# A change to a kernel

A Trainium2 kernel in raw Bass. Each change is traced through the code before it is run; then its result is given, and at the end why.

## The inputs

From the reference program:

~~~python
kernel_name = 'mk_decoder_postln_d1_seqx_r8_1c3205'
~~~

The reference program's inputs, by name, type and shape:

~~~text
x: float32 [4, 256, 256]
ctx_512: float32 [4, 256, 64]
L0_attn_W_qkv: float32 [256, 768]
L0_attn_W_out: float32 [256, 256]
L0_attn_b_out: float32 [256]
L0_xattn_Wq: float32 [64, 64]
L0_xattn_Wk: float32 [64, 64]
L0_xattn_gamma_raw: float32 []
L0_ffn_gate_w: float32 [8, 256]
L0_ffn_w_gate: float32 [8, 128, 256]
L0_ffn_w_up: float32 [8, 128, 256]
L0_ffn_w_down: float32 [8, 256, 128]
L0_ffn_sh_gate: float32 [256, 256]
L0_ffn_sh_up: float32 [256, 256]
L0_ffn_sh_down: float32 [256, 256]
L0_ffn_se_gate_w: float32 [1, 256]
~~~

## The kernel

This version passes the check below. Parts that the changes do not touch are left out, as marked.

~~~python
from contextlib import ExitStack
import concourse.bass as bass
from concourse import mybir
F32 = mybir.dt.float32
BF16 = mybir.dt.bfloat16
I32 = mybir.dt.int32
U32 = mybir.dt.uint32
ALU = mybir.AluOpType
ACT = mybir.ActivationFunctionType
AX = mybir.AxisListType
P = 128
FP8_MAX = 448.0
LN_EPS = 1e-5
TOP_K_RATIO = 0.3
E4M3_LEAST_NORMAL = 2.0 ** -6
E4M3_ROUNDER = 1.5 * 2.0 ** 20
EXPONENT_BITS = 0x7F800000
LOWEST = -3.0e38
def decoder_layer(nc, x, ctx_512, W_qkv, W_out, b_out, Wq, Wk, gamma_raw, gate_w, w_gate, w_up, w_down,
                  sh_gate, sh_up, sh_down, se_gate_w, out):
    B, S, C = x.shape
    TOK = B * S
    NT = TOK // P
    QT = S // P
    KC = C // P
    NH = 16
    HD = C // NH
    HG = P // HD
    D = ctx_512.shape[2]
    SIM_HEADS = 4
    SIM_SCALE = 1.0 / ((D // SIM_HEADS) ** 0.5 * SIM_HEADS)
    TOPK = max(1, int(S * TOP_K_RATIO))
    ROUNDS = (TOPK + 7) // 8
    NE, HM, _ = w_gate.shape
    HS = sh_gate.shape[0]
    NS = HS // P
    NF = NE + NS
    NW = NE + 1
    SLOT = 32
    NG = NH // 4
    ER = 8
    NSF = KC * QT * HG // 2
    assert HM == P and QT == 2 and KC == 2 and D == 64
    es = ExitStack()
    with es:
        def sb(name, shape, dt=F32):
            return es.enter_context(nc.sbuf_tensor(name, shape, dt))
        def sem(name):
            return es.enter_context(nc.semaphore(name))
# ... lines 50 to 65 left out
        ones = sb("ones", [P, P])
        headmask = sb("headmask", [P, HG])
        sel = sb("sel", [P, NH, P], BF16)
        iota = sb("iota", [P, NE])
        halfneg = sb("halfneg", [P, QT])
# ... lines 71 to 90 left out
        cexp = sb("cexp", [P, 1])
        qs = sb("qs", [P, 3, 2 * S])
        qm = sb("qm", [P, 3, 2 * S])
        k8 = sb("k8", [P, KC, S], BF16)
        q8 = sb("q8", [P, 2, KC, S], BF16)
        kmask = sb("kmask", [P, 2, NH, S], BF16)
        v8 = sb("v8", [P, 2, QT, NH, SLOT])
        negm = sb("negm", [P, QT, NH])
        mparts = sb("mparts", [P, QT, P], BF16)
        mT = sb("mT", [P, 2, S], BF16)
        expo = place_gu[:, 0:ER * QT * S].rearrange("p (h t s) -> p h t s", h=ER, t=QT)
        avT = place_qkv[:, 0:NG * S].rearrange("p (g s) -> p g s", g=NG)
        rsum = sb("rsum", [P, QT, NH])
        attn = place_qkv[:, NG * S:NG * S + QT * C].rearrange("p (t c) -> p t c", t=QT)
        aT = sb("aT", [P, KC, S])
# ... lines 106 to 135 left out
        comb_dram = nc.dram_tensor("comb_dram", (B, NW, S), F32, kind="Internal").ap()
        bank = {n: es.enter_context(nc.psum_tensor(n, [P, 512], F32))
                for n in ("SA0", "SA1", "ST0", "ST1", "AV0", "AV1", "MG", "MU")}
        filled = {n: sem("filled_" + n) for n in bank}
        emptied = {n: sem("emptied_" + n) for n in bank}
        place, count = {}, {n: 0 for n in bank}
        def plan(key, name):
            place[key] = (name, count[name])
            count[name] += 1
# ... lines 145 to 148 left out
        for kind in range(2):
# ... lines 150 to 152 left out
            plan(("sim", b), ("SA1", "ST0")[b % 2])
        for n in range(4):
            plan(("xt", n), four[n])
        for n in range(8):
            plan(("qk", n), four[n % 4])
        for n in range(4):
            plan(("v", n), four[n])
        plan(("mx", 0), "ST1")
        plan(("mx", 1), "ST1")
        NWT = 3 * KC * NF // 4
        for n in range(NWT):
            plan(("wt", n), four[n % 4])
        plan(("gw",), "AV0")
        for b in range(B):
            for i in range(NSF):
                plan(("s", b, i), ("SA0", "SA1")[i % 2])
            plan(("mT", b), "SA0")
            for h in range(NH):
                plan(("st", b, h), ("ST0", "ST1")[h % 2])
        for b in range(B + 1):
            if b == 0:
                plan(("at", 0), "MG")
            if b < B:
                for i in range(2):
                    plan(("av", b, i), ("AV0", "AV1")[i])
                for t in range(QT):
                    plan(("avt", b, t), ("AV0", "AV1")[t])
                plan(("aT", b), "AV0")
                plan(("op", b), "AV1")
            if b > 0:
                for f in range(NF // 2):
                    plan(("g", b - 1, f), "MG")
                    plan(("u", b - 1, f), "MU")
                plan(("y", b - 1), "MG")
            if b + 1 < B:
                plan(("at", b + 1), "AV0")
            if b < B:
                plan(("x2t", b), "MU")
                plan(("rt", b), "AV0")
                plan(("cT", b), "AV1")
        def begin_fill(pe, key):
            name, n = place[key]
            if n:
                pe.wait_ge(emptied[name], n)
            return bank[name]
        def end_fill(ins, key):
            ins.then_inc(filled[place[key][0]], 1)
        def full(eng, key):
            name, n = place[key]
            eng.wait_ge(filled[name], n + 1)
            return bank[name]
        def release(ins, key):
            ins.then_inc(emptied[place[key][0]], 1)
        def read_out(eng, key):
            name, n = place[key]
            eng.wait_ge(emptied[name], n + 1)
        ld_ctx, ld_wc, ld_wqkv, ld_small = sem("ld_ctx"), sem("ld_wc"), sem("ld_wqkv"), sem("ld_small")
        ld_x = [sem(f"ld_x{i}") for i in range(2)]
        ld_wg, ld_wu, ld_wd, ld_gw, ld_wout = sem("ld_wg"), sem("ld_wu"), sem("ld_wd"), sem("ld_gw"), sem("ld_wout")
        const_step, consts = sem("const_step"), sem("consts")
        bias_added = sem("bias_added")
        gate_exp = sem("gamma_exp")
        tanh_done, topk_step, adj_done = sem("tanh_done"), sem("topk_step"), sem("adj_done")
        amax_done, gmax_done = sem("amax_done"), sem("gmax_done")
        scales_done = sem("scales_done")
        scaled, expbits, rounder = sem("scaled"), sem("expbits"), sem("rounder")
        q8_done, k8_done, km_done, v_step = sem("q8_done"), sem("k8_done"), sem("kmask_done"), sem("v_step")
        mparts_done = sem("mparts_done")
        av_half = sem("av_half")
        attn_done = sem("attn_done")
        mv_s = [sem(f"mean_var{i}_done") for i in range(3)]
        ve_s = [sem(f"var_eps{i}_done") for i in range(3)]
        rstd_s = [sem(f"rstd{i}_done") for i in range(3)]
        x2_done = sem("x2_done")
        rarg_done, rexp_done, comb_done = sem("router_arg_done"), sem("router_exp_done"), sem("comb_done")
        comb_written, cb_done = sem("comb_written"), sem("cb_done")
        silu_done, hid_done = sem("silu_done"), sem("hid_done")
        yo_done, out_done = sem("yo_done"), [sem(f"out_done{i}") for i in range(2)]
        dve_step = sem("dve_step")
        NP2 = NF // 2
        block = es.enter_context(nc.Block())
        @block.sync
        def _(sp):
            sp.dma_start(ctx_sb[:], ctx_512.rearrange("b (t p) d -> p (b t) d", p=P)).then_inc(ld_ctx, 16)
            sp.dma_start(wc_sb[:, 0, :], Wq).then_inc(ld_wc, 16)
            sp.dma_start(wc_sb[:, 1, :], Wk).then_inc(ld_wc, 16)
            xv = x.rearrange("b (t p) c -> p (b t) c", p=P)
            sp.dma_start(x_sb[:, 0:NT // 2, :], xv[:, 0:NT // 2, :]).then_inc(ld_x[0], 16)
            sp.dma_start(wqkv[:], W_qkv.rearrange("(k p) f -> p k f", p=P)).then_inc(ld_wqkv, 16)
            sp.dma_start(x_sb[:, NT // 2:NT, :], xv[:, NT // 2:NT, :]).then_inc(ld_x[1], 16)
            sp.dma_start(graw[:], gamma_raw.rearrange("(a c) -> a c", a=1).broadcast_to((P, 1))).then_inc(ld_small, 16)
            sp.dma_start(bout[:], b_out.rearrange("(a c) -> a c", a=1).broadcast_to((P, C))).then_inc(ld_small, 16)
            sp.dma_start(wg_nat[:, 0:NE, :], w_gate.rearrange("e h c -> h e c")).then_inc(ld_wg, 16)
            sp.dma_start(wg_nat[:, NE:NF, :], sh_gate.rearrange("(s h) c -> h s c", h=P)).then_inc(ld_wg, 16)
            sp.dma_start(wu_nat[:, 0:NE, :], w_up.rearrange("e h c -> h e c")).then_inc(ld_wu, 16)
            sp.dma_start(wu_nat[:, NE:NF, :], sh_up.rearrange("(s h) c -> h s c", h=P)).then_inc(ld_wu, 16)
            for k in range(KC):
                sp.dma_start(wd_nat[:, k, 0:NE, :], w_down[:, k * P:(k + 1) * P, :].rearrange("e c h -> c e h")).then_inc(ld_wd, 16)
                sp.dma_start(wd_nat[:, k, NE:NF, :], sh_down[k * P:(k + 1) * P, :].rearrange("c (s h) -> c s h", h=P)).then_inc(ld_wd, 16)
            sp.dma_start(gw_nat[0:NE, :], gate_w).then_inc(ld_gw, 16)
            sp.dma_start(gw_nat[NE:NW, :], se_gate_w).then_inc(ld_gw, 16)
            sp.dma_start(wout[:], W_out.rearrange("(k p) o -> p k o", p=P)).then_inc(ld_wout, 16)
            for b in range(B + 1):
                if b >= 1:
                    sp.wait_ge(yo_done, QT * b)
                    sp.dma_start(out[b - 1].rearrange("(t p) c -> p t c", p=P), yo[:, (b - 1) % 2]).then_inc(out_done[(b - 1) % 2], 16)
                if b < B:
                    read_out(sp, ("cT", b))
                    sp.dma_start(comb_dram[b], combT[:]).then_inc(comb_written, 16)
                    sp.wait_ge(comb_written, 16 * (b + 1))
                    if b >= 1:
                        sp.wait_ge(hid_done, NP2 * b)
                    sp.dma_start(cb[:, :, :], comb_dram[b:b + 1].broadcast_to((P, NW, S))).then_inc(cb_done, 16)
            for i in range(2):
                sp.wait_ge(out_done[i], 16 * (B // 2))
            sp.wait_ge(cb_done, 16 * B)
        @block.gpsimd
        def _(pool):
            pool.memset(ident[:], 0.0).then_inc(const_step, 1)
            pool.memset(wcT[:], 0.0).then_inc(consts, 1)
            pool.memset(ctxT, 0.0).then_inc(consts, 1)
            pool.wait_ge(const_step, 1)
            pool.affine_select(out=ident[:], in_=ident[:], compare_op=ALU.not_equal, fill=1.0, base=0,
                               pattern=[[-1, P]], channel_multiplier=1).then_inc(consts, 1)
            pool.memset(identb[:], 0.0).then_inc(const_step, 1)
            pool.memset(headmask[:], 1.0).then_inc(const_step, 1)
            pool.memset(sel[:], 0.0).then_inc(const_step, 1)
            pool.wait_ge(const_step, 4)
            pool.affine_select(out=identb[:], in_=identb[:], compare_op=ALU.not_equal, fill=1.0, base=0,
                               pattern=[[-1, P]], channel_multiplier=1).then_inc(consts, 1)
            pool.affine_select(out=headmask[:], in_=headmask[:], compare_op=ALU.is_ge, fill=0.0, base=0,
                               pattern=[[-HD, HG]], channel_multiplier=1).then_inc(const_step, 1)
            pool.affine_select(out=sel[:], in_=sel[:], compare_op=ALU.not_equal, fill=1.0, base=0,
                               pattern=[[-1, NH], [0, P]], channel_multiplier=1).then_inc(const_step, 1)
            pool.wait_ge(const_step, 6)
            pool.affine_select(out=headmask[:], in_=headmask[:], compare_op=ALU.is_ge, fill=0.0, base=HD - 1,
                               pattern=[[HD, HG]], channel_multiplier=-1).then_inc(consts, 1)
            pool.affine_select(out=sel[:], in_=sel[:], compare_op=ALU.not_equal, fill=1.0, base=-NH,
                               pattern=[[-1, NH], [0, P]], channel_multiplier=1).then_inc(consts, 1)
            pool.memset(ones[:], 1.0).then_inc(consts, 1)
            pool.memset(v8[:], 1.0).then_inc(consts, 1)
            pool.memset(mparts[:], 0.0).then_inc(consts, 1)
            pool.memset(halfneg[:], -0.5).then_inc(const_step, 1)
            pool.wait_ge(consts, 9)
            pool.wait_ge(const_step, 7)
            def quantize(b):
                for kind in range(3):
                    pool.wait_ge(expbits, 3 * b + kind + 1)
                    pool.tensor_scalar(qm[:, kind, :], qm[:, kind, :], E4M3_LEAST_NORMAL, E4M3_ROUNDER,
                                       ALU.max, ALU.mult).then_inc(rounder if kind < 2 else v_step, 1)
                pool.wait_ge(k8_done, b + 1)
                if b >= 2:
                    full(pool, ("st", b - 2, NH - 1))
                for h in range(NH):
                    pool.tensor_scalar(kmask[:, b % 2, h, :], k8[:, h // HG, :], headmask[:, h % HG:h % HG + 1], None,
                                       ALU.mult).then_inc(km_done, 1)
                pool.wait_ge(v_step, 3 * b + 1)
                pool.tensor_tensor(qs[:, 2, :], qs[:, 2, :], qm[:, 2, :], ALU.add).then_inc(v_step, 1)
                pool.wait_ge(v_step, 3 * b + 2)
                if b >= 2:
                    full(pool, ("av", b - 2, 1))
                pool.tensor_tensor(v8[:, b % 2, :, :, 0:HD], qs[:, 2, :].rearrange("p (t h d) -> p t h d", t=QT, h=NH),
                                   qm[:, 2, :].rearrange("p (t h d) -> p t h d", t=QT, h=NH),
                                   ALU.subtract).then_inc(v_step, 1)
            def inv_std(i, n):
                pool.wait_ge(mv_s[i], QT * (n + 1))
                pool.tensor_scalar(vare[:, i, :], mv[:, i, :, 1], LN_EPS, None, ALU.add).then_inc(ve_s[i], 1)
                pool.wait_ge(ve_s[i], n + 1)
                pool.tensor_tensor(rstd[:, i, :], vare[:, i, :], halfneg[:], ALU.pow).then_inc(rstd_s[i], 1)
            def weigh_hidden(b):
                pool.wait_ge(cb_done, 16 * (b + 1))
                if b >= 1:
                    full(pool, ("y", b - 1))
                for f in range(NP2):
                    n = b * NP2 + f
                    read_out(pool, ("u", b, f))
                    for i in range(2):
                        e = min(2 * f + i, NE)
                        ins = pool.tensor_tensor(hid[:, 2 * f + i, :], hid1[:, n % 2, i, :], cb[:, e, :], ALU.mult)
                    ins.then_inc(hid_done, 1)
            quantize(0)
            pool.wait_ge(ld_small, 32)
            for n in range(4):
                full(pool, ("xt", n))
            for t in range(NT):
                pool.tensor_tensor(x_sb[:, t, :], x_sb[:, t, :], bout[:], ALU.add).then_inc(bias_added, 1)
            for b in range(B + 1):
                if b + 1 < B:
                    quantize(b + 1)
                if b < B:
                    inv_std(0, b)
                    inv_std(1, b)
                if b > 0:
                    weigh_hidden(b - 1)
                    inv_std(2, b - 1)
        @block.scalar
        def _(act):
            act.wait_ge(consts, 2)
            src = full(act, ("cw",))
            release(act.copy(wcT[0:D, :, 0:D], src[0:D, 0:2 * D].rearrange("p (k d) -> p k d", k=2)), ("cw",))
            for hf in range(2):
                src = full(act, ("ct", hf))
                release(act.copy(ctxT[0:D, hf * 512:(hf + 1) * 512], src[0:D, :]), ("ct", hf))
            for kind in range(2):
                for hf in range(2):
                    src = full(act, ("cq", kind, hf))
                    release(act.copy(qkcT[:, kind, hf * 512:(hf + 1) * 512], src[:, :]), ("cq", kind, hf))
            for b in range(B):
                src = full(act, ("sim", b))
                release(act.mul(sim[:, QT * b:QT * (b + 1), :], src[:, :].rearrange("p (t s) -> p t s", t=QT), SIM_SCALE), ("sim", b))
            act.wait_ge(ld_small, 32)
            act.activation(gam[:, 0:1], graw[:, :], ACT.Exp, scale=-1.0).then_inc(gate_exp, 1)
            def tanh_sim(b):
                read_out(act, ("sim", b))
                if b >= 1:
                    act.wait_ge(adj_done, QT * b)
                act.activation(sig[:, :, :], sim[:, QT * b:QT * (b + 1), :], ACT.Tanh, scale=0.5).then_inc(tanh_done, 1)
            for n in (0, 2):
                src = full(act, ("xt", n))
                release(act.copy(xT[:, n % 2, (n // 2) * 512:(n // 2 + 1) * 512], src[:, :]), ("xt", n))
            tanh_sim(0)
            for n in range(8):
                hf, kind, g = n // 4, (n // 2) % 2, n % 2
                src = full(act, ("qk", n))
                release(act.copy(qkraw[:, kind, g, hf * 512:(hf + 1) * 512], src[:, :]), ("qk", n))
            for n in range(4):
                src = full(act, ("v", n))
                release(act.copy(vraw[:, 2 * n:2 * n + 2, :], src[:, :].rearrange("p (t c) -> p t c", t=2)), ("v", n))
            def scale_qkv(b):
                act.wait_ge(scales_done, 3)
                for kind in range(3):
                    if b >= 1:
                        act.wait_ge((q8_done, k8_done, v_step)[kind], b if kind < 2 else 3 * b)
                    src = qkraw[:, kind, :, b * S:(b + 1) * S] if kind < 2 else vraw[:, QT * b:QT * (b + 1), :]
                    act.activation(qs[:, kind, :].rearrange("p (t s) -> p t s", t=2), src, ACT.Copy,
                                   scale=inv3[:, kind:kind + 1]).then_inc(scaled, 1)
            scale_qkv(0)
            for n in range(NWT):
                src = full(act, ("wt", n))
                dst = (place_t[:, 0:KC * NF * P], place_t[:, KC * NF * P:2 * KC * NF * P],
                       wdT[:].rearrange("p f c -> p (f c)"))[n // (NWT // 3)]
                m = n % (NWT // 3)
                release(act.copy(dst[:, m * 512:(m + 1) * 512], src[:, :]), ("wt", n))
            src = full(act, ("gw",))
            release(act.copy(gwT[:, :, :], src[:, 0:KC * 16].rearrange("p (k n) -> p k n", k=KC)[:, :, 0:NW]), ("gw",))
            def exponentials(b):
                for h in range(NH):
                    src = full(act, ("st", b, h))
                    grp = (b * NH + h) // 4 - ER // 4
                    if grp >= 0 and grp % 2 == 0:
                        act.wait_ge(av_half, grp // 2 + 1)
                    elif grp >= 0:
                        full(act, ("av", grp // NG, grp % NG // 2))
                    release(act.activation(expo[:, h % ER, :, :], src[:, :].rearrange("p (t s) -> p t s", t=QT), ACT.Exp,
                                           scale=cexp[:, 0:1]), ("st", b, h))
                    if h == NH // 2 + 3:
                        attended(b, 0)
                attended(b, 1)
            def attended(b, i):
                src = full(act, ("av", b, i))
                if b >= 1 and i == 0:
                    full(act, ("avt", b - 1, QT - 1))
                release(act.copy(avT[:, 2 * i:2 * i + 2, :], src[:, :].rearrange("p (g s) -> p g s", g=2)), ("av", b, i))
            for b in range(B + 1):
                if b + 1 < B:
                    scale_qkv(b + 1)
                if b < B:
                    exponentials(b)
                    src = full(act, ("aT", b))
                    if b >= 1:
                        full(act, ("op", b - 1))
                    release(act.copy(aT[:, :, :], src[:, :].rearrange("p (k s) -> p k s", k=KC)), ("aT", b))
                if b + 1 < B:
                    tanh_sim(b + 1)
                if b > 0:
                    for f in range(NP2):
                        n = (b - 1) * NP2 + f
                        src = full(act, ("g", b - 1, f))
                        if n >= 2:
                            read_out(act, ("u", (n - 2) // NP2, (n - 2) % NP2))
                        release(act.activation(silu[:, n % 2, :, :], src[:, :].rearrange("p (f s) -> p f s", f=2),
                                               ACT.Silu), ("g", b - 1, f))
                if b < B:
                    src = full(act, ("x2t", b))
                    release(act.copy(x2T[:, b % 2, :, :], src[:, :].rearrange("p (k s) -> p k s", k=KC)), ("x2t", b))
                    act.wait_ge(rarg_done, 2 * (b + 1))
                    act.activation(rexp[:, :, :], rarg[:, :, :], ACT.Exp).then_inc(rexp_done, 1)
                    src = full(act, ("cT", b))
                    if b >= 1:
                        act.wait_ge(comb_written, 16 * b)
                    release(act.copy(combT[:, :], src[0:NW, 0:S]), ("cT", b))
        @block.vector
        def _(dve):
            steps = [0]
            def step(ins):
                ins.then_inc(dve_step, 1)
                steps[0] += 1
                return steps[0]
            def after(n):
                dve.wait_ge(dve_step, n)
            for e in range(NE):
                dve.memset(iota[:, e:e + 1], float(e))
            def topk_rounds(b, first, last):
                base = b * (4 * ROUNDS - 2)
                if first == 0:
                    read_out(dve, ("sim", b))
                for r in range(first, last):
                    for t in range(QT):
                        if r > 0:
                            dve.wait_ge(topk_step, base + 4 * (r - 1) + 3 + t)
                        src = work[:, t, :] if r else sim[:, QT * b + t, :]
                        dve.max(top8[:, t, :], src).then_inc(topk_step, 1)
                    if r + 1 < ROUNDS:
                        for t in range(QT):
                            dve.wait_ge(topk_step, base + 4 * r + 1 + t)
                            src = work[:, t, :] if r else sim[:, QT * b + t, :]
                            dve.match_replace(work[:, t, :], top8[:, t, :], src, LOWEST).then_inc(topk_step, 1)
            def adjacency(b):
                dve.wait_ge(tanh_done, b + 1)
                after(gamma_step)
                n = step(dve.tensor_scalar(sig[:, :, :], sig[:, :, :], gam[:, 3:4], gam[:, 3:4], ALU.mult, ALU.add))
                dve.wait_ge(topk_step, (b + 1) * (4 * ROUNDS - 2))
                after(n)
                least = (TOPK - 1) % 8
                for t in range(QT):
                    dve.scalar_tensor_tensor(out=adj[:, t, :], in0=sim[:, QT * b + t, :], scalar=top8[:, t, least:least + 1],
                                             in1=sig[:, t, :], op0=ALU.is_ge, op1=ALU.mult).then_inc(adj_done, 1)
            def adjacency_sum(b):
                src = full(dve, ("at", b))
                release(dve.tensor_tensor(adjs[:, :, :], src[:, :].rearrange("p (t s) -> p t s", t=QT),
                                          adj[:, :, :], ALU.add), ("at", b))
            dve.wait_ge(gate_exp, 1)
            n = step(dve.tensor_scalar(gam[:, 1:2], gam[:, 0:1], 1.0, None, ALU.add))
            after(n)
            n = step(dve.reciprocal(gam[:, 2:3], gam[:, 1:2]))
            after(n)
            step(dve.tensor_scalar(gam[:, 3:4], gam[:, 2:3], 0.25, None, ALU.mult))
            gamma_step = step(dve.tensor_scalar(gam[:, 4:5], gam[:, 2:3], -1.0, 2.0, ALU.mult, ALU.add))
            for n in (1, 3):
                src = full(dve, ("xt", n))
                release(dve.tensor_copy(xT[:, n % 2, (n // 2) * 512:(n // 2 + 1) * 512], src[:, :]), ("xt", n))
            def abs_max(kind, j, key, src):
                read_out(dve, key)
                return step(dve.tensor_reduce(amax[:, kind, j:j + 1], src, AX.X, ALU.max, apply_absolute_value=True))
            for n in range(8):
                hf, kind, g = n // 4, (n // 2) % 2, n % 2
                topk_rounds(0, n, n + 1)
                abs_max(kind, 2 * hf + g, ("qk", n), qkraw[:, kind, g, hf * 512:(hf + 1) * 512])
            for n in range(4):
                if n < 2:
                    topk_rounds(0, 8 + n, 9 + n)
                m = abs_max(2, n, ("v", n), vraw[:, 2 * n:2 * n + 2, :].rearrange("p t c -> p (t c)"))
            after(m)
            dve.tensor_reduce(amax3[:, :], amax[:, :, :], AX.X, ALU.max).then_inc(amax_done, 1)
            src = full(dve, ("mx", 0))
            release(dve.tensor_reduce(gmax[:, :], src[0:3, 0:P], AX.X, ALU.max), ("mx", 0))
            read_out(dve, ("mx", 0))
            dve.tensor_scalar(gdiag[:, :], ident[0:3, 0:3], gmax[:, 0:1], None, ALU.mult).then_inc(gmax_done, 1)
            src = full(dve, ("mx", 1))
            release(dve.tensor_scalar(scale3[:, :], src[:, 0:3], 1.0 / FP8_MAX, None, ALU.mult), ("mx", 1))
            read_out(dve, ("mx", 1))
            dve.reciprocal(inv3[:, :], scale3[:, :]).then_inc(scales_done, 1)
            dve.tensor_scalar(cexp[:, :], scale3[:, 0:1], HD ** -0.5, None, ALU.mult).then_inc(scales_done, 1)
            dve.wait_ge(scales_done, 2)
            dve.tensor_scalar(cexp[:, :], cexp[:, :], scale3[:, 1:2], None, ALU.mult).then_inc(scales_done, 1)
            def quantize(b):
                for kind in range(3):
                    dve.wait_ge(scaled, 3 * b + kind + 1)
                    if b >= 1 and kind == 2:
                        dve.wait_ge(v_step, 3 * b)
                    dve.tensor_scalar(qm[:, kind, :].bitcast(I32), qs[:, kind, :].bitcast(I32), EXPONENT_BITS, None,
                                      ALU.bitwise_and).then_inc(expbits, 1)
                for kind in range(2):
                    dve.wait_ge(rounder, 2 * b + kind + 1)
                    n = step(dve.tensor_tensor(qs[:, kind, :], qs[:, kind, :], qm[:, kind, :], ALU.add))
                    after(n)
                    if kind == 0:
                        if b >= 2:
                            full(dve, ("st", b - 2, NH - 1))
                        dst, done = q8[:, b % 2], q8_done
                    else:
                        if b >= 1:
                            dve.wait_ge(km_done, NH * b)
                        dst, done = k8[:, :, :], k8_done
                    dve.tensor_tensor(dst, qs[:, kind, :].rearrange("p (k s) -> p k s", k=KC),
                                      qm[:, kind, :].rearrange("p (k s) -> p k s", k=KC), ALU.subtract).then_inc(done, 1)
            def row_maxima(b, first, last):
                for i in range(first, last):
                    g, t, hp = i // (2 * HG // 2), (i // (HG // 2)) % 2, i % (HG // 2)
                    h = g * HG + 2 * hp
                    src = full(dve, ("s", b, i))
                    release(dve.tensor_reduce(negm[:, t, h:h + 2], src[:, :].rearrange("p (h s) -> p h s", h=2), AX.X,
                                              ALU.max, negate=True), ("s", b, i))
            def split_maxima(b):
                read_out(dve, ("s", b, NSF - 1))
                read_out(dve, ("s", b, NSF - 2))
                if b >= 1:
                    full(dve, ("mT", b - 1))
                dve.tensor_copy(mparts[:, :, 0:NH], negm[:, :, :]).then_inc(mparts_done, 1)
                dve.wait_ge(mparts_done, 2 * b + 1)
                dve.tensor_tensor(mparts[:, :, NH:2 * NH], negm[:, :, :], mparts[:, :, 0:NH], ALU.subtract).then_inc(mparts_done, 1)
                src = full(dve, ("mT", b))
                if b >= 2:
                    full(dve, ("st", b - 2, NH - 1))
                release(dve.tensor_copy(mT[:, b % 2, :], src[:, 0:S // 2].bitcast(BF16)), ("mT", b))
            def statistics(i, src):
                for t in range(QT):
                    n = step(dve.bn_stats(stats[:, i, t, :], src[:, t, :]))
                for t in range(QT):
                    after(n - QT + 1 + t)
                    dve.bn_aggr(mv[:, i, t, :], stats[:, i, t, :]).then_inc(mv_s[i], 1)
            def attention_out(b):
                for t in range(QT):
                    src = full(dve, ("avt", b, t))[:, :].rearrange("p (h s) -> p h s", h=NH)
                    n = step(dve.reciprocal(rsum[:, t, :], src[:, :, HD]))
                    after(n)
                    n = step(dve.tensor_scalar(rsum[:, t, :], rsum[:, t, :], scale3[:, 2:3], None, ALU.mult))
                    after(n)
                    if b >= 1 and t == 0:
                        full(dve, ("aT", b - 1))
                    release(dve.tensor_tensor(attn[:, t, :].rearrange("p (h d) -> p h d", h=NH), src[:, :, 0:HD],
                                              rsum[:, t, :].unsqueeze(2).broadcast_to((P, NH, HD)), ALU.mult), ("avt", b, t))
                src = full(dve, ("op", b))
                dve.wait_ge(bias_added, NT)
                release(dve.tensor_tensor(pre1[:, :, :], src[:, :].rearrange("p (t c) -> p t c", t=QT),
                                          x_sb[:, QT * b:QT * (b + 1), :], ALU.add), ("op", b))
                read_out(dve, ("op", b))
                statistics(0, pre1)
                dve.wait_ge(rstd_s[0], b + 1)
                n = step(dve.tensor_scalar(rg[:, :], rstd[:, 0, :], gam[:, 4:5], None, ALU.mult))
                after(n)
                for t in range(QT):
                    n = step(dve.tensor_scalar(pre1[:, t, :], pre1[:, t, :], mv[:, 0, t, 0:1], rg[:, t:t + 1],
                                               ALU.subtract, ALU.mult))
                after(n)
                n = step(dve.tensor_tensor(pre2[:, :, :], pre1[:, :, :], adjs[:, :, :], ALU.add))
                after(n)
                statistics(1, pre2)
                dve.wait_ge(rstd_s[1], b + 1)
                for t in range(QT):
                    dve.tensor_scalar(x2[:, b % 2, t, :], pre2[:, t, :], mv[:, 1, t, 0:1], rstd[:, 1, t:t + 1],
                                      ALU.subtract, ALU.mult).then_inc(x2_done, 1)
            def hidden(b, f):
                n = b * NP2 + f
                dve.wait_ge(emptied["MG"], place[("g", b, f)][1] + 1)
                if n >= 2:
                    dve.wait_ge(hid_done, n - 1)
                src = full(dve, ("u", b, f))
                release(dve.tensor_tensor(hid1[:, n % 2, :, :], src[:, :].rearrange("p (f s) -> p f s", f=2),
                                          silu[:, n % 2, :, :], ALU.mult), ("u", b, f))
            def experts_out(b):
                src = full(dve, ("y", b))
                release(dve.tensor_tensor(pre1[:, :, :], src[:, :].rearrange("p (t c) -> p t c", t=QT),
                                          x2[:, b % 2], ALU.add), ("y", b))
                read_out(dve, ("y", b))
                statistics(2, pre1)
                dve.wait_ge(rstd_s[2], b + 1)
                if b >= 2:
                    dve.wait_ge(out_done[b % 2], 16 * (b // 2))
                for t in range(QT):
                    dve.tensor_scalar(yo[:, b % 2, t, :], pre1[:, t, :], mv[:, 2, t, 0:1], rstd[:, 2, t:t + 1],
                                      ALU.subtract, ALU.mult).then_inc(yo_done, 1)
            def router(b):
                src = full(dve, ("rt", b))[:, 0:QT * 16].rearrange("p (t n) -> p t n", t=QT)
                release(dve.tensor_copy(rsc[:, :, :], src[:, :, 0:NW]), ("rt", b))
                read_out(dve, ("rt", b))
                for t in range(QT):
                    n = step(dve.max(rtop[:, t, :], rsc[:, t, 0:NE]))
                dve.tensor_scalar(rarg[:, :, 1], rsc[:, :, NE], -1.0, None, ALU.mult).then_inc(rarg_done, 1)
                after(n)
                dve.tensor_tensor(rarg[:, :, 0], rtop[:, :, 1], rtop[:, :, 0], ALU.subtract).then_inc(rarg_done, 1)
                for t in range(QT):
                    n = step(dve.max_index(ridx[:, t, :], rtop[:, t, :], rsc[:, t, 0:NE]))
                after(n)
                n = step(dve.tensor_copy(ridf[:, :, :], ridx[:, :, 0:2]))
                dve.wait_ge(rexp_done, b + 1)
                n = step(dve.tensor_scalar(rden[:, :, :], rexp[:, :, :], 1.0, None, ALU.add))
                after(n)
                n = step(dve.reciprocal(rw[:, :, :], rden[:, :, :]))
                after(n)
                n = step(dve.tensor_tensor(rw2[:, :, 0], rexp[:, :, 0], rw[:, :, 0], ALU.mult))
                after(n)
                for t in range(QT):
                    for j in range(2):
                        w = rw[:, t, 0:1] if j == 0 else rw2[:, t, 0:1]
                        n = step(dve.tensor_scalar(hot[:, t, j, :], iota[:, :], ridf[:, t, j:j + 1], w, ALU.is_equal, ALU.mult))
                after(n)
                if b >= 1:
                    full(dve, ("cT", b - 1))
# ... lines 642 to 648 left out
            for b in range(B + 1):
# ... lines 650 to 655 left out
                if b == 0:
                    row_maxima(1, 0, NSF)
                    topk_rounds(1, ROUNDS // 2, ROUNDS)
                else:
                    for f in range(NP2):
                        if nxt:
# ... lines 662 to 675 left out
        def _(pe):
            def transposes(key, pieces):
                dst = begin_fill(pe, key)
                for put, src in pieces:
                    ins = pe.transpose(put(dst), src, ident[0:src.shape[0], 0:src.shape[0]])
                end_fill(ins, key)
            pe.wait_ge(consts, 3)
            pe.wait_ge(ld_wc, 32)
            transposes(("cw",), [(lambda d, k=k: d[0:D, k * D:(k + 1) * D], wc_sb[:, k, :]) for k in range(2)])
# ... lines 685 to 726 left out
            pe.wait_ge(gmax_done, 1)
            pe.wait_ge(consts, 7)
            dst = begin_fill(pe, ("mx", 1))
            end_fill(pe.matmul(dst[:, 0:3], ones[0:3, :], gdiag[:, :], start=True, stop=True), ("mx", 1))
            pe.wait_ge(ld_wg, 32)
            for n in range(NWT):
# ... lines 733 to 737 left out
                for j in range(4):
                    s = 4 * (n % (NWT // 3)) + j
                    if which < 2:
                        src = (wg_nat, wu_nat)[which][:, s % NF, (s // NF) * P:(s // NF + 1) * P]
                    else:
                        src = wd_nat[:, s % KC, s // KC, :]
                    pieces.append((lambda d, j=j: d[:, j * P:(j + 1) * P], src))
# ... lines 745 to 747 left out
            def adjacency_transposes(b):
                pe.wait_ge(adj_done, QT * (b + 1))
                transposes(("at", b), [(lambda d, i=i, j=j: d[:, i * S + j * P:i * S + (j + 1) * P], adj[:, j, i * P:(i + 1) * P])
                                       for i in range(QT) for j in range(QT)])
            def query_scores(b, first, last):
                if first == 0:
                    pe.wait_ge(q8_done, b + 1)
                    pe.wait_ge(km_done, NH * (b + 1))
                for i in range(first, last):
                    g, t, hp = i // (2 * HG // 2), (i // (HG // 2)) % 2, i % (HG // 2)
                    h = g * HG + 2 * hp
                    dst = begin_fill(pe, ("s", b, i))
                    end_fill(pe.matmul(dst[:, :], q8[:, b % 2, g, t * P:(t + 1) * P], kmask[:, b % 2, h:h + 2, :],
                                       start=True, stop=True), ("s", b, i))
            def maxima_across(b):
                pe.wait_ge(mparts_done, 2 * (b + 1))
                pe.wait_ge(consts, 9)
                dst = begin_fill(pe, ("mT", b))
                for t in range(QT):
                    ins = pe.transpose(dst[:, t * P // 2:(t + 1) * P // 2].bitcast(BF16), mparts[:, t, :], identb[:, :])
                end_fill(ins, ("mT", b))
            def key_scores(b, h):
                dst = begin_fill(pe, ("st", b, h))
                for t in range(QT):
                    pe.matmul(dst[:, t * S:(t + 1) * S], kmask[:, b % 2, h, t * P:(t + 1) * P], q8[:, b % 2, h // HG, :],
                              start=True, stop=False)
                    ins = pe.matmul(dst[:, t * S:(t + 1) * S], sel[:, h, :], mT[:, b % 2, :], start=False, stop=True)
                end_fill(ins, ("st", b, h))
            def attend(b, grp):
                key = ("av", b, grp // 2)
                dst = begin_fill(pe, key) if grp % 2 == 0 else bank[place[key][0]]
                if grp == 0:
                    pe.wait_ge(v_step, 3 * (b + 1))
                for h in range(4 * grp + 2, 4 * grp + 4):
                    read_out(pe, ("st", b, h))
                for t in range(QT):
                    for j in range(4):
# ... lines 785 to 787 left out
                if grp % 2:
                    end_fill(ins, key)
                else:
                    ins.then_inc(av_half, 1)
            def attention_out(b):
# ... lines 793 to 809 left out
            def experts_in(b, f, name, w):
                dst = begin_fill(pe, (name, b, f))
                for i in range(2):
                    for k in range(KC):
                        ins = pe.matmul(dst[:, i * S:(i + 1) * S], w[:, k, 2 * f + i, :], x2T[:, b % 2, k, :],
                                        start=(k == 0), stop=(k == KC - 1))
                end_fill(ins, (name, b, f))
            def experts_out(b):
                dst = begin_fill(pe, ("y", b))
                for t in range(QT):
                    for f in range(NF):
                        if t == 0 and f % 2 == 0:
                            pe.wait_ge(hid_done, NP2 * b + f // 2 + 1)
                        ins = pe.matmul(dst[:, t * C:(t + 1) * C], hid[:, f, t * P:(t + 1) * P], wdT[:, f, :],
                                        start=(f == 0), stop=(f == NF - 1))
                end_fill(ins, ("y", b))
# ... lines 826 to 844 left out
            for b in range(B + 1):
# ... lines 846 to 855 left out
                if b == 0:
                    query_scores(1, 0, NSF)
                    maxima_across(1)
                else:
                    for f in range(NP2):
                        experts_in(b - 1, f, "g", wgT)
# ... lines 862 to 871 left out
_INS = ['x', 'ctx_512', 'L0_attn_W_qkv', 'L0_attn_W_out', 'L0_attn_b_out', 'L0_xattn_Wq', 'L0_xattn_Wk',
        'L0_xattn_gamma_raw', 'L0_ffn_gate_w', 'L0_ffn_w_gate', 'L0_ffn_w_up', 'L0_ffn_w_down',
        'L0_ffn_sh_gate', 'L0_ffn_sh_up', 'L0_ffn_sh_down', 'L0_ffn_se_gate_w']
_OUTS = [((4, 256, 256), 'float32')]
def kernel(**inputs):
# ... lines 877 to 882 left out
    for name in _INS:
        a = _np.ascontiguousarray(inputs[name])
        arrays[f"in_{name}_dram"] = a
        args.append(nc.dram_tensor(f"in_{name}_dram", a.shape, _mybir.dt.from_np(a.dtype), kind="ExternalInput").ap())
    for i, (shape, dtype) in enumerate(_OUTS):
        dt = _mybir.dt.from_np(_np.dtype(dtype))
        args.append(nc.dram_tensor(f"out_{i}_dram", shape, dt, kind="ExternalOutput").ap())
# ... lines 890 to 893 left out
~~~

## The check

Each version is built for the chip and then run in the instruction-level simulator with its race detector on. The run must end, and the outputs must be finite and agree with the reference within bounds. A version can fail by a data race, a semaphore race, a deadlock, NaN or inf, wrong values, a read of memory that it has not written, or a refusal by the build. The simulator fills memory that was never written with NaN and refuses most reads of bytes that still belong to an earlier tile.

## Change 1, to the kernel above

~~~diff
--- before.py
+++ after.py
@@ -215,7 +215,7 @@
         tanh_done, topk_step, adj_done = sem("tanh_done"), sem("topk_step"), sem("adj_done")
         amax_done, gmax_done = sem("amax_done"), sem("gmax_done")
         scales_done = sem("scales_done")
-        scaled, expbits, rounder = sem("scaled"), sem("expbits"), sem("rounder")
+        scaled = sem("scaled")
         q8_done, k8_done, km_done, v_step = sem("q8_done"), sem("k8_done"), sem("kmask_done"), sem("v_step")
         mparts_done = sem("mparts_done")
         av_half = sem("av_half")
@@ -296,16 +296,6 @@
             pool.wait_ge(consts, 9)
             pool.wait_ge(const_step, 7)
             def quantize(b):
-                for kind in range(3):
-                    pool.wait_ge(expbits, 3 * b + kind + 1)
-                    pool.tensor_scalar(qm[:, kind, :], qm[:, kind, :], E4M3_LEAST_NORMAL, E4M3_ROUNDER,
-                                       ALU.max, ALU.mult).then_inc(rounder if kind < 2 else v_step, 1)
-                pool.wait_ge(k8_done, b + 1)
-                if b >= 2:
-                    full(pool, ("st", b - 2, NH - 1))
-                for h in range(NH):
-                    pool.tensor_scalar(kmask[:, b % 2, h, :], k8[:, h // HG, :], headmask[:, h % HG:h % HG + 1], None,
-                                       ALU.mult).then_inc(km_done, 1)
                 pool.wait_ge(v_step, 3 * b + 1)
                 pool.tensor_tensor(qs[:, 2, :], qs[:, 2, :], qm[:, 2, :], ALU.add).then_inc(v_step, 1)
                 pool.wait_ge(v_step, 3 * b + 2)
@@ -380,7 +370,7 @@
                 release(act.copy(vraw[:, 2 * n:2 * n + 2, :], src[:, :].rearrange("p (t c) -> p t c", t=2)), ("v", n))
             def scale_qkv(b):
                 act.wait_ge(scales_done, 3)
-                for kind in range(3):
+                for kind in (1, 0, 2):
                     if b >= 1:
                         act.wait_ge((q8_done, k8_done, v_step)[kind], b if kind < 2 else 3 * b)
                     src = qkraw[:, kind, :, b * S:(b + 1) * S] if kind < 2 else vraw[:, QT * b:QT * (b + 1), :]
@@ -516,14 +506,19 @@
             dve.wait_ge(scales_done, 2)
             dve.tensor_scalar(cexp[:, :], cexp[:, :], scale3[:, 1:2], None, ALU.mult).then_inc(scales_done, 1)
             def quantize(b):
-                for kind in range(3):
-                    dve.wait_ge(scaled, 3 * b + kind + 1)
+                for kind in (1, 0, 2):
+                    dve.wait_ge(scaled, 3 * b + (1, 0, 2).index(kind) + 1)
                     if b >= 1 and kind == 2:
                         dve.wait_ge(v_step, 3 * b)
-                    dve.tensor_scalar(qm[:, kind, :].bitcast(I32), qs[:, kind, :].bitcast(I32), EXPONENT_BITS, None,
-                                      ALU.bitwise_and).then_inc(expbits, 1)
-                for kind in range(2):
-                    dve.wait_ge(rounder, 2 * b + kind + 1)
+                    n = step(dve.tensor_scalar(qm[:, kind, :].bitcast(I32), qs[:, kind, :].bitcast(I32), EXPONENT_BITS, None,
+                                               ALU.bitwise_and))
+                    after(n)
+                    rounder = dve.tensor_scalar(qm[:, kind, :], qm[:, kind, :], E4M3_LEAST_NORMAL, E4M3_ROUNDER,
+                                                ALU.max, ALU.mult)
+                    if kind == 2:
+                        rounder.then_inc(v_step, 1)
+                        break
+                    after(step(rounder))
                     n = step(dve.tensor_tensor(qs[:, kind, :], qs[:, kind, :], qm[:, kind, :], ALU.add))
                     after(n)
                     if kind == 0:
@@ -531,11 +526,16 @@
                             full(dve, ("st", b - 2, NH - 1))
                         dst, done = q8[:, b % 2], q8_done
                     else:
-                        if b >= 1:
-                            dve.wait_ge(km_done, NH * b)
                         dst, done = k8[:, :, :], k8_done
                     dve.tensor_tensor(dst, qs[:, kind, :].rearrange("p (k s) -> p k s", k=KC),
                                       qm[:, kind, :].rearrange("p (k s) -> p k s", k=KC), ALU.subtract).then_inc(done, 1)
+                dve.wait_ge(consts, 5)
+                dve.wait_ge(k8_done, b + 1)
+                if b >= 2:
+                    full(dve, ("st", b - 2, NH - 1))
+                for h in range(NH):
+                    dve.tensor_scalar(kmask[:, b % 2, h, :], k8[:, h // HG, :], headmask[:, h % HG:h % HG + 1], None,
+                                      ALU.mult).then_inc(km_done, 1)
             def row_maxima(b, first, last):
                 for i in range(first, last):
                     g, t, hp = i // (2 * HG // 2), (i // (HG // 2)) % 2, i % (HG // 2)
~~~

### Trace

**Step 1. Hunks in order.**
- Semaphore line: `expbits` and `rounder` are deleted; `scaled` stays.
- Pool `quantize`: loses the rounder pass on `qm[:, 0..2]`, the wait on `k8_done`, the wait on `st` and the 16 `kmask` writes with `km_done`. It keeps the v part.
- Act `scale_qkv`: kinds are issued 1, 0, 2 on `qs`, `scaled`.
- DVE `quantize`, first part: kinds 1, 0, 2; exponent mask, then rounder on DVE, stepped by `dve_step`. Kind 2 increments `v_step` and leaves the loop.
- DVE `quantize`, second part: the `km_done` wait before `k8` goes; `consts` 5 and `k8_done` waits come in, and 16 `kmask` writes with `km_done`.

**Step 2. Deleted names.** Does a printed line still use the semaphores `expbits` or `rounder`? Their only printed uses were in the two `quantize` bodies, and both are gone. In DVE, `rounder` is now a local instruction, bound before `rounder.then_inc(v_step, 1)` and `after(step(rounder))`. Each path attaches one increment. Closed on the printed lines.

**Step 3. Matching `scaled` with kinds.** Act increments `scaled` once per kind. For b=0: 1 means kind 1, 2 means kind 0, 3 means kind 2. DVE waits `3 * b + (1, 0, 2).index(kind) + 1`, and the index gives kind 1→0, kind 0→1, kind 2→2, so the waits are 1, 2, 3. For b=2: 7, 8, 9; for b=3: 10, 11, 12. Act is a strict FIFO per the Trainium skill (PSUM page), so each count names one instruction. The tuple `(q8_done, k8_done, v_step)[kind]` is still indexed by kind itself, not by position: kind 1 waits `k8_done`, kind 0 `q8_done`. Correct pairing.

**Step 4. Rewriting `qs` and `qm` for the next batch.** Act overwrites `qs[:, 1]` for b=1 after `k8_done` ≥ 1, which comes from the subtract that last reads `qs[:, 1]` and `qm[:, 1]`. Kind 0 waits `q8_done` ≥ 1 in the same way. Kind 2 waits `v_step` ≥ 3, Pool's last reader. DVE's mask write to `qm[:, 1]` follows `scaled` ≥ 4, which follows `k8_done` ≥ 1, so the old readers have finished. For `qm[:, 2]` DVE itself keeps `dve.wait_ge(v_step, 3 * b)`. No write overtakes a reader.

**Step 5. The read-after-write chain on DVE.** The Trainium skill (VectorE page) warns that the pipeline flush does not make a same-engine read-after-write safe; each link needs its wait.
- Mask writes `qm`; `after(n)` precedes the rounder.
- Rounder writes `qm`; `after(step(rounder))` precedes the add.
- Add writes `qs`; `after(n)` precedes the subtract.
- Subtract writes `k8` with `k8_done`; `dve.wait_ge(k8_done, b + 1)` precedes the first `kmask` read.

At b=0 that count is 1; at b=3 it is 4, one per call. Every link has a wait.

**Step 6. `v_step` now has two incrementing engines. Can a wait be met by the wrong one?** At b=0 DVE raises it to 1; Pool waits 1, adds, raises to 2; waits 2, subtracts, raises to 3. At b=1 DVE waits 3 before its mask, so its increment to 4 cannot come earlier; Pool waits 4, then gives 5 and 6. At b=3 DVE waits 9, gives 10, Pool gives 11 and 12. Pool's calls need 3b+1, which only DVE can supply. PE waits `3 * (b + 1)`, always Pool's subtract. At most one increment is outstanding at a time, so every value has a single author.

Pool's reads: `qs[:, 2]` came from Act, seen by DVE through `scaled` 3b+3, then passed on with `v_step` 3b+1. `qm[:, 2]` comes from the incrementing rounder. Both are ordered.

**Step 7. The removed `km_done` wait before `k8`.** Formerly another engine read `k8`. Could the b=1 subtract overwrite `k8` while the b=0 masking reads it? Both are on DVE now, and in-order issue alone is not taken as completion. But between them, at b=1, stand the mask, rounder and add with `after` waits on `dve_step`, all issued after the 16 `kmask` instructions in a FIFO engine; the mask's completion implies that theirs is past. Those waits close the overwrite.

**Step 8. `kmask` and `headmask`.** `consts` counts, in Pool order: wcT 1, ctxT 2, ident 3, identb 4, headmask 5 (the second select), sel 6, ones 7, v8 8, mparts 9. Thus 5 is the finished headmask. The skill's GPSIMD warning is that cores can run ahead into the next instruction, but an instruction's increment waits for all eight cores and each core is FIFO, so 5 is not reached early. Besides, DVE earlier consumed `("mx", 1)`, which PE filled after `consts` 7, reinforcing the order.

Slot reuse: at b=2 `kmask[:, 0]` was read by PE for b=0. `full(dve, ("st", b - 2, NH - 1))` waits for the last key-score matmul; matmuls complete in program order by the skill's TensorE page, and that batch's query scores feed the maxima those key scores need. The wait covers every reader. PE's `km_done` count is 16(b+1): 16, 32, 48, 64, now raised by one FIFO engine. Matches.

**Step 9. Legality and values.** `kmask` out is bf16, `k8` in is bf16, the scalar is an fp32 `[P, 1]` column, all in SBUF from partition 0. The rounder takes two immediates on fp32, in place with identical addresses. Both engines compute fp32, and the products by 0 or 1 and the power-of-two scaling are exact. No new memory is allocated. Values are unchanged.

**Step 10. Deadlock.** Does the new order make a cycle? Of waits on other engines, DVE's `quantize(b)` gains only `consts` 5 (Pool's opening instructions, depending on nothing outside Pool) and a repeat of the `st` wait already present for `q8`. Kind 2 is now behind that `st(b-2)` wait: at b=2 it needs `st(0, 15)`. Act's `scale_qkv(2)` is issued after `exponentials(0)`, which itself consumed `st(0, 15)`, so DVE cannot reach b=2 data before it anyway. At b=3 the same holds with `st(1, 15)` and `exponentials(1)`. Act's kind 2 waits for `v_step` 3b, from Pool's previous batch; Pool's only other wait there is `av(b-2)`. Pool has lost waits, not gained any. The call sites of DVE's `quantize` are in lines left out; the old version also held Pool on DVE's kind 2 mask and DVE on Pool's rounder, so one dependency loop has become shorter.

**Step 11. Weighing.** No fault found. The riskiest new access is the DVE overwrite of `k8` without `km_done`, closed by the `after(n)` following the exponent mask; next is the shared `v_step`, closed by `dve.wait_ge(v_step, 3 * b)`. The remaining doubt is the unseen call sites. The forecast is a pass.

Verdict before the run: it passes the check (chance of passing: 91 in 100).

### Result

The version failed with a data race.

~~~text
RaceCondition: Single-core race (core 0)
WRITE(mparts) without proper synchronization with prior op WRITE(mparts) which is Pool instruction #20, but this WRITE is only synchronized with Pool instructions through #18.
Prior Instruction I-128 :  PL Memset out=[dt.bfloat16@mparts_set:[[256, 128], [1, 256]]] mode=Const constant=0  update:S[consts]++1
Current Instruction I-914 : DVE TensorCopy wait:S[emptied_SA0]>=11 out=[dt.bfloat16@mparts_set:[[256, 128], [128, 2], [1, 16]]] in=[dt.float32@negm_set:[[32, 128], [1, 32]]]  update:S[mparts_done]++1
~~~

## Trying a fix

The message sets DVE's `tensor_copy` into `mparts` (I-914) against Pool's zeroing `pool.memset(mparts[:], 0.0)`, Pool instruction #20; DVE is ordered only through #18. The memsets of `ones`, `v8` and `mparts` bring `consts` to 7, 8 and 9. PE's wait for `consts` 7 before `("mx", 1)` hands DVE the `ones` memset, which fits #18; the new `dve.wait_ge(consts, 5)` adds nothing beyond it. Formerly DVE waited for `rounder`, which Pool raised only after its own wait for `consts` 9. Moving the rounder to DVE removed that hidden order. A late memset could zero the copied maxima. The repair can put `consts` 9 before DVE's first `mparts` write. Raising the count of the new wait does so and still covers `headmask`.

~~~diff
--- before.py
+++ after.py
@@ -530,5 +530,5 @@
                     dve.tensor_tensor(dst, qs[:, kind, :].rearrange("p (k s) -> p k s", k=KC),
                                       qm[:, kind, :].rearrange("p (k s) -> p k s", k=KC), ALU.subtract).then_inc(done, 1)
-                dve.wait_ge(consts, 5)
+                dve.wait_ge(consts, 9)
                 dve.wait_ge(k8_done, b + 1)
                 if b >= 2:
~~~

The wait stands in `quantize(0)`, after `q8_done` and before `km_done` can reach 16. PE needs both for the scores that feed `negm`, so DVE must pass it before `split_maxima(0)` and the copy into `mparts`. Pool reaches nine through its opening instructions, which await only `const_step`, so no cycle arises and no memory is added. The risk left is another order that `rounder` carried to a left-out line; the printed accesses show none. Chance of passing: 92 in 100.

The patched version passed the check.

The run confirms that ordering DVE's first `mparts` write after the ninth `consts` increment cures the race; the patched version was not run on a chip. The wait also holds the first `kmask` writes behind the memsets of `v8` and `mparts`, though of Pool's constants they need only `headmask`. A `consts` 9 wait before the copy in `split_maxima` would be narrower; no run tested it.

## Why change 1 failed

The rule comes from the code and the message: DVE's first write to `mparts` needs a wait that covers Pool's memset of it. Before the change a second path gave the same order as `rounder`: PE waited on Pool's `km_done` before the score fills that DVE reads. On a chip DVE's long chain makes a late memset unlikely, but nothing in the failing version forbids it.

The trace in hindsight. Step 8 and the missing visit to `split_maxima` lost the case. Step 8 listed "v8 8, mparts 9", took `("mx", 1)`, filled after `consts` 7, as reinforcement without asking what lies past 7, and closed at 5 because only `headmask` was asked about. It was assumed that the new wait need cover only the buffer DVE newly reads. Step 8 also checked only the counts of `km_done`, not what PE's wait on it had ordered while Pool raised it.

Step 2 treated the deleted `rounder` as a name, and step 10 saw "DVE on Pool's rounder" go but judged it only for deadlock. No step asked what else that wait had ordered. The printed code answers: Pool's `pool.wait_ge(consts, 9)` before the old rounder pass, and `dve.tensor_copy(mparts[:, :, 0:NH], negm[:, :, :])`, whose own waits name only banks `SA0` and `SA1` at b=0.

Step 9 calls the scaling a power of two; `E4M3_ROUNDER` is 1.5 times one. The product with a masked power of two is still exact. The order steps 3 to 7 describe is unchanged in the patched version.

To carry over. When work moves from one engine to another and a cross-engine wait goes with it, or a wait that stays is now met by another engine, list every earlier read and write of the former partner that the wait also ordered, initial memsets included, and find what now orders each one that still needs it.
